# A change to a kernel

A Trainium2 kernel in raw Bass. Each change is traced through the code before it is run; then its result is given, and at the end why.

## The inputs

From the reference program:

~~~python
kernel_name = 'mk_conv_attn_hybrid_d2_conv_nhwc1024_r4_ac42e3'
~~~

The reference program's inputs, by name, type and shape:

~~~text
x: float32 [16, 16, 16, 256]
L0_conv_t: float32 [16]
L0_conv_weights1: float32 [16, 16, 16, 2]
L0_conv_ke_weights: float32 [4, 8, 32]
L0_conv_ke_bias: float32 [1, 1, 32]
L1_attn_W_q: float32 [256, 256]
L1_attn_W_k: float32 [256, 256]
L1_attn_W_v: float32 [256, 256]
L1_attn_W_o: float32 [256, 256]
L1_ffn_router_w: float32 [256, 8]
L1_ffn_w_fc: float32 [8, 256, 1024]
L1_ffn_w_proj: float32 [8, 1024, 256]
~~~

## The kernel

This version passes the check below. Parts that the changes do not touch are left out, as marked.

~~~python
from contextlib import ExitStack
import numpy as np
import concourse.bass as bass
from concourse import mybir
F32 = mybir.dt.float32
BF16 = mybir.dt.bfloat16
F32R = mybir.dt.float32r
I32 = mybir.dt.int32
ALU = mybir.AluOpType
ACT = mybir.ActivationFunctionType
AX_X = mybir.AxisListType.X
P = 128
B, HT, WI, D = 16, 16, 16, 256
TOK = B * HT * WI
SEQ = HT * WI
NT = TOK // P
DH = D // P
# ... lines 18 to 22 left out
CB = B // CHUNKS
CT = CB * DH
GN_EPS, LN_EPS = 1e-5, 1e-5
E, DFF = 8, 1024
FC = DFF // P
PICKS = 2
BATCHES = (0, 4), (4, 4), (8, 4), (12, 4)
# ... lines 30 to 32 left out
RIDE = 2 * E
VW = D + RIDE
WHERE = 3 * P
# ... lines 36 to 42 left out
ROW_W, ROW_ID = D, D + E
ROW = D + E + 1
REGION = TOK + GS
LATE = 3
RESIDENT = E - LATE
# ... lines 48 to 51 left out
assert (EARLY * SEQ * PICKS * RESIDENT // E - RESIDENT * (GS - 1) + GS - 1) // GS >= AHEAD
# ... lines 53 to 58 left out
TWO_PI = 2.0 * np.pi
PI_LOW = 3.1415925
def two_pi_parts():
    parts, rest = [], TWO_PI
    for _ in range(3):
        step = 2.0 ** (np.floor(np.log2(rest)) - 8)
        parts.append(float(np.floor(rest / step) * step))
        rest -= parts[-1]
    return parts + [float(np.float32(rest))]
# ... lines 68 to 70 left out
def split(a, parts):
    ends = np.cumsum(parts)
    return [a[:, int(end - n):int(end)] for end, n in zip(ends, parts)]
def constants():
# ... lines 75 to 99 left out
    return {
        "dft": dft.astype(f), "masks": masks.astype(f), "group": np.concatenate([np.kron(np.eye(P // 8), np.full((8, 8), 1 / n)) for n in (16, 8 * SEQ)], axis=1).astype(f),
# ... lines 102 to 104 left out
def hybrid_block(nc, x_tok_d, x_ch_d, time_in_d, conv_in_d, w_in_d, attn_in_d, w_ffn_d, c_ident_d, c_idft_d, c_fill_d,
                 c_ids_d, c_numbers_d, out_d, slots_d):
    with ExitStack() as ctx:
# ... lines 108 to 110 left out
        def place(area, name, shape, dt=F32):
            at = filled.setdefault(area, AREAS[area][0])
            size = -(-int(np.prod(shape[1:])) * 4 // 32) * 32
            assert at + size <= AREAS[area][1], (area, name)
            filled[area] = at + size
            return nc.alloc_sbuf_tensor_at(name, shape, dt, offset=start + at)
        EXPERT = (DH * DFF + FC * D) * 4
# ... lines 118 to 123 stand in the diff
            "always": (0, ALWAYS_BYTES),
            "softmax": (ALWAYS_BYTES, ALWAYS_BYTES + Z_BYTES),
            "h_low": (ALWAYS_BYTES, ALWAYS_BYTES + Z_BYTES),
            "ffn": (ALWAYS_BYTES + Z_BYTES, weights_at),
            "weights": (weights_at, end),
# ... lines 129 to 135 stand in the diff
        def tl(name, shape, dt=F32):
            return place("tail", name, shape, dt)
        def cv(name, shape, dt=F32):
            return place("conv", name, shape, dt)
        def ff(name, shape, dt=F32):
            return place("ffn", name, shape, dt)
        def ps(name):
            return ctx.enter_context(nc.psum_tensor(name, [P, 512], F32))
        def sem(name):
            return ctx.enter_context(nc.semaphore(name))
        ident = place("always", "ident", [P, P])
        slot_w = place("always", "slot_w", [P, GROUPS, 2])
        slot_id = place("always", "slot_id", [P, GROUPS, 2], I32)
        table = place("always", "table", [P, 4, GROUPS], I32)
        order = place("always", "order", [P, E], I32)
        add_id = place("always", "add_id", [P, 2], I32)
        warm = place("always", "warm", [P, 1])
# ... lines 153 to 185 left out
        zr = at("zr", [P, NG, B, HT])
        zi = at("zi", [P, NG, B, HT])
        at("between", [P, 24])
        x = at("x", [P, NT, D])
        power = tl("power", [P, 6])
        attn_in = tl("attn_in", [P, sum(ATTN_PARTS)])
        ident_in, causal, counting, experts, router = split(attn_in[:, :], ATTN_PARTS)
        counting = counting.rearrange("p (n q) -> p n q", n=2)
        ranks, regions = experts[:, 0:E], experts[:, E:2 * E]
        router = router.rearrange("p (h e) -> p h e", h=DH)
# ... lines 196 to 202 stand in the diff
        g_t = tl("g_t", [P, DH, SEQ])
        v_b = [place(area, f"v_b{n}", [P, 2, VW]) for n, area in enumerate(("tail", "attention"))]
        causal_16 = at("causal_16", [P, P], BF16)
        ident_16 = at("ident_16", [P, P], BF16)
        ids = at("ids", [P, NT], I32)
        fill = place("sent", "fill", [P, 2, ROW])
        rows = place("sent", "rows", [P, NT, ROW])
# ... lines 210 to 215 left out
        p_b = place("softmax", "p_b", [P, 3 * P])
        p_t = place("softmax", "p_t", [P, 3 * P])
# ... lines 218 to 232 left out
        before = tl("before", [P, E * BT])
# ... lines 234 to 237 left out
        slot = place("always", "slot", [P, PICKS, NT], I32)
        tail_f = tl("tail_f", [P, E])
        tail = place("always", "tail", [P, E], I32)
        numbers = place("always", "numbers", [P, FULL, E])
# ... lines 242 to 249 left out
        counts = place("always", "counts", [P, 5, E])
        expert_at = place("always", "expert_at", [P, E])
        region_at = place("always", "region_at", [P, E])
        steps_at = place("always", "steps_at", [P, 2, E])
        expert_step = steps_at[:, 1]
        done = place("always", "done", [P, E])
        offset = place("always", "offset", [P, 3, E + 1])
        half_units = place("always", "half_units", [P, 4, E])
        half_past = place("always", "half_past", [P, 3, HALVES, E])
        half_plan = place("always", "half_plan", [P, 5, HALVES])
        w_ffn = place("weights", "w_ffn", [P, E, DH * DFF + FC * D])
        h_low = [place("h_low", "h_lo0", [P, FC // 2, GS], F32R)]
# ... lines 262 to 272 left out
        psT1, psT2, psG, psV, psS, psP, psO, psI = banks = [ps(n) for n in (
            "psT1", "psT2", "psG", "psV", "psS", "psP", "psO", "psI")]
        ld_emb, ld_qkvo, ld_conv, ld_attn, ld_ident, ld_idft = (
            sem(n) for n in ("ld_emb", "ld_qkvo", "ld_conv", "ld_attn", "ld_ident", "ld_idft"))
        ld_x = [sem("ld_x_first"), sem("ld_x_rest")]
        ld_xc = [sem(f"ld_xc{c}") for c in range(CHUNKS)]
        emb_step, emb_ready, sin_ready, temb_mm, temb_step, temb_ready = (
            sem(n) for n in ("emb_step", "emb_ready", "sin_ready", "temb_mm", "temb_step", "temb_ready"))
        mix_built, wabs_step, wabs_ready, norm_mm, inv_step, inv_ready = (
            sem(n) for n in ("mix_built", "wabs_step", "wabs_ready", "norm_mm", "inv_step", "inv_ready"))
        qkvo_mm, qkvo_ready = sem("qkvo_mm"), sem("qkvo_ready")
        gn_raw, gn_stats, gn_mm, gn_sq, gn_var, gn_sd, gn_inv, gn_rs, gn_done, gn_done_dve = (
            sem(n) for n in ("gn_raw", "gn_stats", "gn_mm", "gn_sq", "gn_var", "gn_sd", "gn_inv", "gn_rs", "gn_done", "gn_done_dve"))
        dft_mm, z_ready, mix_mm, spec_ready = (sem(n) for n in ("dft_mm", "z_ready", "mix_mm", "spec_ready"))
        idft_step, idft_ready = sem("idft_step"), sem("idft_ready")
        spec_upper, idft_mm, x1_ready, xn_ready = (
            sem(n) for n in ("spec_upper", "idft_mm", "x1_ready", "xn_ready"))
        colsum_mm, route_w, vot_mm, vot_ready, ride_mm, ride_ready = (
# ... lines 291 to 296 stand in the diff
            sem(n) for n in ("mask_ready", "nmax_ready", "probs_ready", "pt_mm", "pt_ready", "pv_mm", "rinv_ready"))
        x2_ready, xn2_ready, ride_read, logits_ready, gap_scaled = (
            sem(n) for n in ("x2_ready", "xn2_ready", "ride_read", "logits_ready", "gap_scaled"))
        power_ready = sem("power_ready")
        ld_route, ld_numbers, ids_ready, pick_step, ones_ready = (
            sem(n) for n in ("ld_route", "ld_numbers", "ids_ready", "pick_step", "ones_ready"))
        pool_passed, dve_passed, sp_passed, act_passed = (
            sem(n) for n in ("pool_passed", "dve_passed", "sp_passed", "act_passed"))
        top_step, gap_ready, ratio_ready, weights_ready, before_ready = (
            sem(n) for n in ("top_step", "gap_ready", "ratio_ready", "weights_ready", "before_ready"))
        where_mm, where_read, slot_step, slot_ready = (
            sem(n) for n in ("where_mm", "where_read", "slot_step", "slot_ready"))
        stored_first, stored_next, stored_late, stored_last = (sem(n) for n in ("stored_first", "stored_next", "stored_late", "stored_last"))
        scattered_early, scattered_ending = sem("scattered_early"), sem("scattered_ending")
        spec_lower = sem("spec_lower")
        wabs_summed, exp_loaded = sem("wabs_summed"), sem("exp_loaded")
        known_added, known_mm, known_read, known_step, order_ready, first_step, first_ready, sorted_ready, located, row_ready = (
            sem(n) for n in ("known_added", "known_mm", "known_read", "known_step", "order_ready", "first_step", "first_ready", "sorted_ready", "located", "row_ready"))
        carry_ready = sem("carry_ready")
        half_step, halves_ready = sem("half_step"), sem("halves_ready")
        counts_mm, plan_step, plan_ready, filled_up, idle_stored = (
            sem(n) for n in ("counts_mm", "plan_step", "plan_ready", "filled_up", "idle_stored"))
        ld_w = sem("ld_w")
        xg_loaded, xg_t_mm, x_hi_ready, x_lo_ready, meta_read, up_mm, gelu_done, h_hi_ready, h_ready = (
            sem(n) for n in ("xg_loaded", "xg_t_mm", "x_hi_ready", "x_lo_ready", "meta_read", "up_mm", "gelu_done", "h_hi_ready", "h_ready"))
        fc_hi_ready, fc_lo_ready, pj_hi_ready, down_mm, y_ready, id_ready, y_added = (
            sem(n) for n in ("fc_hi_ready", "fc_lo_ready", "pj_hi_ready", "down_mm", "y_ready", "id_ready", "y_added"))
        pj_lo_ready = [sem(f"pj_lo_ready{a}") for a in range(2)]
        def gn_tile(c, n):
            at = (c * CB + n // DH) * SEQ
            return xc[:, n % DH, at:at + SEQ]
        def mix_bank(half, og):
            return (psS, psP, psO, (psI, psT1)[half])[og]
# ... lines 330 to 334 left out
        def on(b):
            return not isinstance(b, int) or 0 <= b < B
        def later(b):
            return not isinstance(b, int) or b > 0
        def weights_in(eng, n):
# ... lines 340 to 342 left out
            eng.dma_start(w_ffn[:, (n + LATE) % E, :],
# ... lines 344 to 368 left out
        def batch_at(last_and):
            return [j for j, (b, n) in enumerate(BATCHES) if b + n - 1 == last_and]
        def batch_of(b):
            return max(j for j, (first, n) in enumerate(BATCHES) if first <= b)
        def tiles_in(j):
            return 2 * BATCHES[j][1]
        def norms_in(k):
            return (0 if on(k - 2) else 2), (4 if on(k + 2) else 2)
        def counts_in(j):
            bank, at = (psI, 0) if j == len(BATCHES) - 1 else (psP, WHERE)
            return bank[:, at:at + E * tiles_in(j)]
# ... lines 380 to 387 left out
        def hidden_in(g, c):
            return (psG, psV, psT2, psT1)[c][:, :].rearrange("p (f n) -> p f n", f=2)[:, :, 0:parts_of(g) * P]
# ... lines 390 to 407 left out
        def _(sp):
# ... lines 409 to 418 left out
            for n, at in enumerate((slice(0, NT // 4), slice(NT // 4, NT))):
                sp.dma_start(x[:, at, :], x_tok_d.rearrange("(n p) d -> p n d", p=P)[:, at, :]).then_inc(ld_x[n], 16)
# ... lines 421 to 430 left out
            def store(b, landed):
                sp.wait_ge(x2_ready, b * 2 + 2)
                sp.dma_start(out_d[bass.ds(b * SEQ, SEQ)].rearrange("(s p) d -> p s d", p=P),
# ... lines 434 to 442 left out
            def gather(g):
                if g:
                    sp.wait_ge(xg_t_mm, g)
                    sp.wait_ge(meta_read, 2 * g)
                load_group(sp, g)
# ... lines 448 to 451 left out
            gather(0)
# ... lines 453 to 455 left out
            gather(1)
            gathered(1)
            weights_in(sp, 2)
            store(B - 1, stored_last)
            gather(2)
            gathered(2)
            weights_in(sp, 3)
# ... lines 463 to 474 stand in the diff
            sp.wait_ge(idle_stored, 16)
            gather(AHEAD)
            gathered(AHEAD)
            sp.wait_ge(xn2_ready, 2 * B)
            sp.wait_ge(pv_mm, B)
            for n in range(RESIDENT, E):
                weights_in(sp, n)
            sp.wait_ge(y_added, added_before(GROUPS))
        @block.gpsimd
        def _(pool):
# ... lines 485 to 510 left out
            nc.gpsimd.tensor_tensor(idft_parts[MC:2 * MC, :], idft[:, :], idft_parts[0:MC, :].bitcast(F32),
                                    ALU.subtract).then_inc(idft_ready, 1)
# ... lines 513 to 515 left out
            def root(k):
                first, end = norms_in(k)
                end += 2 if end == 4 else 0
                pool.wait_ge(var_ready, k + 3)
                nc.gpsimd.tensor_tensor(roots[:, k + 2, first:end], ve[:, first:end], power[:, first:end],
# ... lines 521 to 531 left out
            def pool_slot(k):
                if on(k - 2) or on(k + 2):
# ... lines 534 to 547 left out
            def add(g):
                n = parts_of(g)
                if later(g):
# ... lines 551 to 561 left out
            def proj_lower(g, halves=range(2)):
                planned(pool, g)
                e = pool.value_load(table[0:1, 0, bass.ds(g, 1)], min_val=0, max_val=E - 1)
                for a in halves:
                    pool.wait_ge(pj_hi_ready, g * 2 + a + 1)
                    nc.gpsimd.tensor_tensor(
                        pj_lo[:, 4 * a:4 * a + 4, :],
                        w_ffn[:, bass.ds(e, 1), (2 + a) * DFF:(3 + a) * DFF].rearrange("p a (c d) -> p (a c) d", d=D),
                        pj_hi[:, 4 * a:4 * a + 4, :].bitcast(F32), ALU.subtract).then_inc(pj_lo_ready[a], 1)
# ... lines 571 to 591 left out
        def _(act):
# ... lines 593 to 615 left out
            normalised(2, range(5, CT))
            normalised(3, range(CT - GN_BY_DVE))
            act.wait_ge(temb_ready, 1)
            nc.scalar.activation(tpow[:, :], tabs[:, :], ACT.Exp, scale=-1.0).then_inc(exp_loaded, 1)
            def copy(out, src, done, **kw):
                nc.scalar.activation(out, src, ACT.Copy, **kw).then_inc(done, 1)
            def normed_in(b):
# ... lines 623 to 629 stand in the diff
            def probs_out(b):
                act.wait_ge(pt_mm, b + 1)
                if later(b):
                    act.wait_ge(pv_mm, b)
                copy(p_t[:, :], psP[:, 0:3 * P], pt_ready)
            def values(b):
                act.wait_ge(v_mm, b + 1)
# ... lines 637 to 639 left out
                for s, bank in enumerate((psV, psT2)):
                    copy(v_b[b % 2][:, s, :], bank[:, 0:VW], v_ready)
            def pick_ratio(j):
                act.wait_ge(gap_scaled, j + 1)
                if later(j):
# ... lines 645 to 647 left out
            def softmax(b):
                act.wait_ge(nmax_ready, b + 1)
                if later(b):
# ... lines 651 to 656 left out
            def upper_spec(p):
                if p > 1:
                    act.wait_ge(idft_mm, 2 * p - 2)
                this = spec[:, p * 2 * SEQ:(p + 1) * 2 * SEQ]
                copy(spec_parts[0:MC, p % 2, :], this, spec_upper)
                copy(spec_parts[MC:2 * MC, p % 2, :], this, spec_upper)
# ... lines 663 to 668 left out
            def first_table():
                act.wait_ge(located, 1)
                copy(table[:, 0, 0:AHEAD], first_at[:, :], first_ready, bias=float(LATE))
                copy(table[:, 2, 0:AHEAD], first_at[:, :], first_ready, scale=16.0, bias=16.0)
# ... lines 673 to 679 left out
            def act_slot(k):
                if k == B:
                    x_upper(0)
                if on(k - 1):
# ... lines 684 to 689 left out
                    for j in batch_at(k - 4):
                        pick_ratio(j)
                if on(k):
                    keys_in(k)
                if on(k + 1):
                    if later(k + 1):
                        act.wait_ge(t1_mm, k + 1)
# ... lines 697 to 702 stand in the diff
                    proj_upper(0, 0)
                    for j in batch_at(k - 4):
                        pick_ratio(j)
                    gelu(0, 0)
                    act.wait_ge(stored_next, 16 * (EARLY + 5 - STORED_FIRST))
                    cast(0, 0)
                if on(k):
                    values(k)
                if on(k + 1):
                    normed_in(k + 1)
                if on(k - 3) and k < B:
# ... lines 714 to 716 left out
                if k % 2 == 0 and on(k + 4):
                    upper_spec(k // 2 + 2)
                if k == EARLY + 4:
                    act.wait_ge(sorted_ready, 1)
                    copy(order[:, :], expert_at[:, :], order_ready)
                    copy(region_at[:, :], expert_at[:, :], order_ready, scale=float(REGION))
# ... lines 723 to 733 left out
            def fc_upper(g, par, parts=range(DH), known=None):
# ... lines 735 to 738 left out
                for a in parts:
                    copy(fc_hi[par][:, a, :], w_ffn[:, bass.ds(e, 1), a * DFF:(a + 1) * DFF].rearrange("p a f -> p (a f)"),
                         fc_hi_ready)
            def proj_upper(g, a):
                e = expert_of(g)
                if later(g):
                    act.wait_ge(down_mm, g * 2 + a - 1)
                copy(pj_hi[:, 4 * a:4 * a + 4, :],
                     w_ffn[:, bass.ds(e, 1), (2 + a) * DFF:(3 + a) * DFF].rearrange("p a (c d) -> p (a c) d", d=D),
                     pj_hi_ready)
            def x_upper(g):
                act.wait_ge(xg_t_mm, g + 1)
                if later(g):
                    act.wait_ge(up_mm, g * 4)
                n = parts_of(g) * P
                copy(x_hi[:, :, 0:n], rows_bank(g)[:, :].rearrange("p (h n) -> p h n", h=DH)[:, :, 0:n], x_hi_ready)
# ... lines 755 to 758 left out
            def outputs(g):
                act.wait_ge(down_mm, g * 2 + 2)
                if later(g):
                    act.wait_ge(y_added, added_before(g))
                n = parts_of(g)
                for s, bank in enumerate((psP, psO)[:n]):
                    nc.scalar.activation(y[:, s, :], bank[:, 0:D], ACT.Copy,
                                         scale=slot_w[:, bass.ds(g, 1), s]).then_inc(y_ready, 2 // n)
            def cast(g, c):
                act.wait_ge(gelu_done, g * 4 + c + 1)
                copy(h_hi[:, 2 * c:2 * c + 2, :], hidden_in(g, c), h_hi_ready)
# ... lines 770 to 776 left out
            def act_group(g, par):
# ... lines 778 to 816 left out
                        outputs(g - 1)
                    gelu(g, 2)
                    gelu(g, 3)
                if g_on(g + 1) and not relieved(g):
                    x_upper(g + 1)
                if g_on(g + 2) and not (isinstance(g, int) and g + 2 <= AHEAD):
                    load_planned(g + 2)
                if g_on(g + 1):
# ... lines 825 to 831 stand in the diff
            copy(g_t[:, :, :], psT2[:, :], vot_ready)
            act.wait_ge(ride_mm, 1)
            nc.scalar.activation(vo_w[:, :, D:D + E], psT1[:, 0:DH * E].rearrange("p (h e) -> p h e", h=DH),
                                 ACT.Copy).then_inc(ride_ready, 1)
            run_attention(act, act_slot)
            run_groups(act, act_group)
            outputs(GROUPS - 1)
        @block.vector
        def _(dve):
            steps = [0]
            def link(ins):
                steps[0] += 1
# ... lines 844 to 849 stand in the diff
            dve.wait_ge(ld_emb, 16)
            a, turns, near = ang[:, 0, :], ang[:, 1, :], ang[:, 2, :]
            link(v.tensor_scalar(a, t_row[:, :], angles[:, 0:1], None, ALU.mult))
            link(v.tensor_scalar(turns, a, 1 / TWO_PI, MAGIC, ALU.mult, ALU.add))
            link(v.tensor_scalar(turns, turns, MAGIC, None, ALU.subtract))
            for turn in two_pi_parts():
                link(v.scalar_tensor_tensor(a, turns, -turn, a, ALU.mult, ALU.add))
            link(v.tensor_scalar(a, a, PI_LOW, -PI_LOW, ALU.min, ALU.max))
# ... lines 858 to 869 left out
            def time_weights():
                dve.wait_ge(temb_mm, 1)
                for c in range(2):
                    v.tensor_scalar(temb[:, c, :], psT1[:, c * HT:(c + 1) * HT], bias[:, c:c + 1], None,
# ... lines 874 to 888 left out
            def gn_variance(c):
                dve.wait_ge(gn_mm, c + 1)
                bank = gn_bank(c)
                v.tensor_copy(gmu[:, c, :], bank[:, CT:2 * CT]).then_inc(gn_sq, 1)
                dve.wait_ge(gn_sq, 2 * c + 1)
                v.tensor_tensor(gsq[:, c, :], bank[:, CT:2 * CT], gmu[:, c, :], ALU.mult).then_inc(gn_sq, 1)
                dve.wait_ge(gn_sq, 2 * c + 2)
                v.scalar_tensor_tensor(gvar[:, c, :], bank[:, 0:CT], GN_EPS, gsq[:, c, :], ALU.add,
                                       ALU.subtract).then_inc(gn_var, 1)
# ... lines 898 to 954 left out
            def sums_inverse(b):
                dve.wait_ge(probs_ready, b * 2 + 2)
                if later(b):
                    dve.wait_ge(logits_ready, b)
                v.reciprocal(rinv[:, :], rsum[:, :]).then_inc(rinv_ready, 1)
            def attn_out(b):
# ... lines 961 to 963 left out
                for s in range(2):
                    v.scalar_tensor_tensor(x_in[:, s, :], (psO, psT1)[s][:, 0:D], rinv[:, s:s + 1], x_in[:, s, :],
# ... lines 966 to 971 left out
            def variances(k):
                first, end = norms_in(k)
                dve.wait_ge(stats_ready, sum(on(n - 2) + on(n + 2) for n in range(-2, k + 1)))
                for n in range(first, end):
# ... lines 976 to 978 left out
                ins = v.tensor_scalar(ve[:, first:end], mv[:, first:end, 1], LN_EPS, None, ALU.add)
                if end == 4:
                    ins = v.tensor_scalar(ve[:, 4:6], mv[:, 2:4, 1], LN_EPS, None, ALU.add)
                ins.then_inc(var_ready, 1)
            def shifts(k):
                first, end = norms_in(k)
                dve.wait_ge(roots_ready, k + 3)
                v.scalar_tensor_tensor(shift[:, k + 2, first:end], mv[:, first:end, 0], -1.0, roots[:, k + 2, first:end],
                                       ALU.mult, ALU.mult).then_inc(shift_ready, 1)
            def normalise(b, k):
                alone(xn2_ready, 2 * b)
# ... lines 990 to 994 left out
            def highest(b):
                dve.wait_ge(s_mm, b + 1)
                if later(b):
# ... lines 998 to 1002 left out
            def ride_in(b):
                dve.wait_ge(v_ready, 2 * b + 2)
                v.tensor_tensor(ride[:, :, :], v_b[b % 2][:, :, D + E:VW], wide(roots[:, b, 4:6]), ALU.mult).then_inc(ride_read, 1)
            def logits_in(b):
                dve.wait_ge(ride_read, b + 1)
                at = 2 * (b - BATCHES[batch_of(b)][0])
                for s, bank in enumerate((psO, psT1)):
                    ins = v.scalar_tensor_tensor(logits[:, at + s, :], bank[:, D:D + E], rinv[:, s:s + 1], ride[:, s, :],
                                                 ALU.mult, ALU.add)
                ins.then_inc(logits_ready, 1)
            def pick(j, n):
# ... lines 1014 to 1033 left out
                if n == 1:
                    if later(j):
                        dve.wait_ge(ratio_ready, j)
                    v.tensor_tensor(gap[:, every], best[:, 1, every], best[:, 0, every], ALU.subtract).then_inc(gap_ready, 1)
# ... lines 1038 to 1043 left out
            def count_picks(j):
# ... lines 1045 to 1047 left out
                done = [3 * j]
                def then(ins):
                    done[0] += 1
                    ins.then_inc(before_ready, 1)
                    dve.wait_ge(before_ready, done[0])
                if later(j):
# ... lines 1054 to 1060 left out
                done[0] += 1
                dve.wait_ge(before_ready, done[0])
# ... lines 1063 to 1131 left out
            def order_counts():
# ... lines 1133 to 1135 left out
                known_then(v.tensor_tensor(expert_step[:, 0:E - 1], expert_at[:, 1:E], expert_at[:, 0:E - 1], ALU.subtract))
# ... lines 1137 to 1143 left out
            def first_ones():
                v.memset(done[:, :], 0.0).then_inc(first_step, 1)
# ... lines 1146 to 1148 left out
            def first_counts():
                first_then(v.tensor_scalar(first_groups, known_key[:, 0:RESIDENT], 1.0 / GS, (0.5 - GS / 2) / GS, ALU.mult, ALU.add))
                first_then(v.tensor_scalar(first_groups, first_groups, MAGIC, None, ALU.add))
                first_then(v.tensor_scalar(first_groups, first_groups, MAGIC, None, ALU.subtract))
# ... lines 1153 to 1157 left out
            def first_rows():
                some, n = slice(0, RESIDENT - 1), RESIDENT
                jump = steps_at[:, 0, some]
                first_then(v.tensor_copy(done[:, 0:1], first_ends[:, 0:1]))
                first_then(v.tensor_tensor(done[:, 1:n], first_ends[:, 1:n], first_ends[:, 0:n - 1], ALU.subtract))
                first_then(v.tensor_scalar(jump, expert_step[:, some], float(REGION), None, ALU.mult))
                first_then(v.scalar_tensor_tensor(jump, done[:, some], -float(GS), jump, ALU.mult, ALU.add))
                first_then(v.tensor_tensor(first_sum[:, :, :, some], first_past[:, :, some].unsqueeze(1).broadcast_to([P, 2, AHEAD, n - 1]),
                                           steps_at[:, :, some].unsqueeze(2).broadcast_to([P, 2, AHEAD, n - 1]), ALU.mult))
                first_then(v.tensor_reduce(first_plan[:, :, :], first_sum[:, :, :, some], AX_X, ALU.add))
                v.scalar_tensor_tensor(first_plan[:, 0, :], first_numbers, float(GS), first_plan[:, 0, :],
                                       ALU.mult, ALU.add).then_inc(row_ready, 1)
            def lower_spec(p):
                dve.wait_ge(spec_upper, 2 * p + 2)
                if p > 1:
                    dve.wait_ge(idft_mm, 2 * p - 2)
# ... lines 1174 to 1179 stand in the diff
                        alone(known_mm, 1)
                    where_in(j)
                    if j == KNOWN:
                        known_in()
                if on(k - 3) or on(k + 1):
                    shifts(k - 1)
                if on(k - 2):
                    alone(x2_ready, 2 * k - 2)
                    statistics(k - 2, 0)
                if not on(k + 2) and on(k - 2):
# ... lines 1190 to 1202 left out
                if k == B - 1:
                    alone(spec_upper, B)
                    fc_lower(0, 0, expert_of(0), range(0, 1))
                if on(k - 1):
# ... lines 1207 to 1216 left out
                if on(k + 2):
                    conv_out(k + 2)
                    alone(x1_ready, k + 3)
                    statistics(k + 2, 2)
                if on(k + 2):
# ... lines 1222 to 1228 left out
                    spec_of(1, 3)
                if on(k - 1):
                    attn_out(k - 1)
                if k == EARLY + 4:
                    first_counts()
                if k == B - 1:
                    fc_lower(0, 0, expert_of(0), range(1, DH))
# ... lines 1236 to 1241 stand in the diff
                    logits_in(k - 1)
                if k % 2 == 0 and on(k + 4):
                    lower_spec(k // 2 + 2)
                if k == EARLY + 2:
                    first_ones()
                if k == EARLY + 5:
                    first_rows()
# ... lines 1249 to 1257 left out
            n_slots, n_groups, ends, ones, whole = (counts[:, n] for n in range(5))
# ... lines 1259 to 1269 left out
            def plan_groups():
# ... lines 1271 to 1276 left out
                step(v.tensor_scalar(n_groups, n_groups, MAGIC, None, ALU.subtract))
            def plan_ends():
                step(v.tensor_tensor(n_groups, n_groups, done[:, :], ALU.subtract))
                step(v.tensor_tensor_scan(whole, ones, n_groups, 0.0, ALU.mult, ALU.add))
                step(v.tensor_scalar(ends, whole, float(REST), None, ALU.min))
                step(v.scalar_tensor_tensor(jump, done[:, :], float(GS), region_at[:, :], ALU.mult, ALU.add))
                step(v.tensor_scalar(off[:, 0:1], jump[:, 0:1], -1.0, None, ALU.mult))
                step(v.scalar_tensor_tensor(off[:, 1:E], ends[:, 0:E - 1], float(GS), jump[:, 1:E], ALU.mult, ALU.subtract))
                step(v.memset(off[:, E:E + 1], -BIG))
                step(v.tensor_tensor(jump, off[:, 1:E + 1], off[:, 0:E], ALU.subtract))
# ... lines 1287 to 1293 left out
            def plan_row_table():
                step(v.scalar_tensor_tensor(plan[:, 0, :], numbers[:, 0:REST, 0], float(GS), plan[:, 0, :], ALU.mult, ALU.subtract))
                step(v.tensor_scalar(plan[:, 0, :], plan[:, 0, :], off[:, 0:1], None, ALU.subtract))
# ... lines 1297 to 1307 left out
            def plan_weight_table():
                step(v.tensor_scalar(plan[:, 3, :], plan[:, 2, :], float(RESIDENT), float(-E), ALU.is_ge, ALU.mult))
                step(v.scalar_tensor_tensor(plan[:, 3, :], plan[:, 2, :], float(LATE), plan[:, 3, :], ALU.add, ALU.add))
# ... lines 1311 to 1322 left out
            def half_counts():
                half(v.tensor_scalar(units, n_slots, 1.0 / UNIT, 63.5 / UNIT, ALU.mult, ALU.add))
                half(v.tensor_scalar(units, units, MAGIC, None, ALU.add))
                half(v.tensor_scalar(units, units, MAGIC, None, ALU.subtract))
                half(v.tensor_copy(twice[:, 0:1], ends[:, 0:1]))
                half(v.tensor_tensor(twice[:, 1:E], ends[:, 1:E], ends[:, 0:E - 1], ALU.subtract))
                half(v.tensor_tensor(twice, twice, done[:, :], ALU.add))
                half(v.tensor_scalar(twice, twice, 2.0, None, ALU.mult))
                half(v.tensor_tensor(left, units, twice, ALU.subtract))
                half(v.tensor_scalar(left, left, 0.0, None, ALU.max))
            def half_ends_in():
                half(v.tensor_tensor_scan(half_ends, ones, left, 0.0, ALU.mult, ALU.add))
                half(v.tensor_tensor(left, left, half_ends, ALU.subtract))
# ... lines 1336 to 1342 left out
                half(v.tensor_tensor(next_h, next_h, past_h, ALU.subtract))
# ... lines 1344 to 1349 left out
            def half_weights():
                half(v.tensor_tensor(base_h, next_h, expert_at[:, :].unsqueeze(1).broadcast_to([P, HALVES, E]), ALU.mult))
                half(v.tensor_reduce(expert, base_h, AX_X, ALU.add))
                half(v.tensor_copy(table[:, 3, FULL:GROUPS], expert))
                half(v.tensor_reduce(position, past_h, AX_X, ALU.add))
                half(v.tensor_scalar(position, position, float(E - 1), None, ALU.min))
                half(v.tensor_scalar(weights_of, position, float(RESIDENT), float(-E), ALU.is_ge, ALU.mult))
                half(v.scalar_tensor_tensor(weights_of, position, float(LATE), weights_of, ALU.add, ALU.add))
                half(v.tensor_copy(table[:, 0, FULL:GROUPS], weights_of))
                half(v.tensor_scalar(landed, position, 16.0, 16.0, ALU.mult, ALU.add))
# ... lines 1360 to 1367 stand in the diff
                    lower(fc_lo[par][:, a, :], w_ffn[:, bass.ds(e, 1), a * DFF:(a + 1) * DFF].rearrange("p a f -> p (a f)"),
                          fc_hi[par][:, a, :], fc_lo_ready)
            def x_lower(g):
                dve.wait_ge(x_hi_ready, g + 1)
                n = parts_of(g) * P
                lower(x_lo[:, :, 0:n], rows_bank(g)[:, :].rearrange("p (h n) -> p h n", h=DH)[:, :, 0:n], x_hi[:, :, 0:n], x_lo_ready)
            def hidden(g, c):
                dve.wait_ge(gelu_done, g * 4 + c + 1)
# ... lines 1376 to 1379 left out
                lower(h_low[c // 2][:, c % 2 * 2:c % 2 * 2 + 2, 0:n], h, h_hi[:, 2 * c:2 * c + 2, 0:n], h_ready)
            def proj_lower(g, halves):
                e = expert_of(g)
                for a in halves:
                    dve.wait_ge(pj_hi_ready, g * 2 + a + 1)
                    lower(pj_lo[:, 4 * a:4 * a + 4, :],
                          w_ffn[:, bass.ds(e, 1), (2 + a) * DFF:(3 + a) * DFF].rearrange("p a (c d) -> p (a c) d", d=D),
                          pj_hi[:, 4 * a:4 * a + 4, :], pj_lo_ready[a])
            def slot_meta(g):
                at = dve.value_load(table[0:1, 3, bass.ds(g, 1)], min_val=0, max_val=E - 1) + ROW_W
                n = parts_of(g)
                alone(xg_loaded, g * 16 + 16)
                v.tensor_copy(slot_w[:, bass.ds(g, 1), 0:n].rearrange("p a s -> p s a"), xg[:, 0:n, bass.ds(at, 1)]).then_inc(meta_read, 1)
                v.tensor_copy(slot_id[:, bass.ds(g, 1), 0:n].rearrange("p a s -> p s a"),
                              xg[:, 0:n, ROW_ID:ROW_ID + 1].bitcast(I32)).then_inc(meta_read, 1)
            def between(g, c):
# ... lines 1396 to 1409 left out
                if g == 0 and c == 1:
                    pick(last, 0)
                    alone(stored_late, 32)
                    alone(xn2_ready, 2 * B - 2)
                if g == 1 and c == 1:
                    alone(counts_mm, 1)
# ... lines 1416 to 1470 left out
                    hidden(g, 1)
                    slot_meta(g + 1)
                    hidden(g, 2)
                    hidden(g, 3)
                    x_lower(g + 1)
            dve.wait_ge(spec_ready, WI)
            lower_spec(0)
# ... lines 1478 to 1483 stand in the diff
            statistics(B - 1, 0)
            variances(B + 1)
            run_groups(dve, dve_group)
        @block.tensor
        def _(pe):
            mm = nc.tensor.matmul
            pe.wait_ge(ld_emb, 16)
            pe.wait_ge(sin_ready, 1)
            mm(psT1[:, 0:HT], temb_rw[:, :], emb[:, :], start=True, stop=True)
            mm(psT1[:, HT:2 * HT], temb_iw[:, :], emb[:, :], start=True, stop=True).then_inc(temb_mm, 1)
            pe.wait_ge(ld_conv, 16)
            def group_means(c):
# ... lines 1496 to 1498 left out
                bank = gn_bank(c)
                for n in range(2):
                    mm(bank[:, 0:2 * CT], group[:, 0, :], gst[:, c, :, 3 * n:3 * n + 2].rearrange("p n k -> p k n"),
                       start=(n == 0), stop=False)
                mm(bank[:, 0:CT], group[:, 1, :], gst[:, c, :, 2], start=False, stop=False)
                mm(bank[:, 0:CT], group[:, 1, :], gst[:, c, :, 5], start=False, stop=True).then_inc(gn_mm, 1)
            def fold(w, m, bank):
                for a in range(DH):
                    for e in range(DH):
                        ins = mm(bank[:, a * D:(a + 1) * D], w[:, e, a * P:(a + 1) * P], m[:, e, :],
                                 start=(e == 0), stop=(e == DH - 1))
                ins.then_inc(qkvo_mm, 1)
            def spectra(half, groups=range(NG)):
                cols = slice(half * SEQ // 2, (half + 1) * SEQ // 2)
                for g in groups:
                    for j in range(4):
                        for hh in range(DH):
                            ins = mm(banks[g][32 * j:32 * j + 32, cols], dft[:, hh, :],
                                     xc[:, hh, :].rearrange("p (n i) -> p i n", i=WI)[:, 4 * g + j, cols],
                                     start=(hh == 0), stop=(hh == DH - 1))
# ... lines 1519 to 1524 left out
            for og in range(NG):
                ins = mm(psI[:, og * HT:(og + 1) * HT],
# ... lines 1527 to 1540 left out
            def mix_of(half, og):
                if half:
                    pe.wait_ge(spec_ready, min(4 * og + 4, 12))
                if half and og == NG - 1:
                    pe.wait_ge(ride_ready, 1)
                for g in range(NG):
                    for n, (w, z) in enumerate(((mix_r, zr), (mix_i, zi))):
                        if og == 0:
                            pe.wait_ge(z_ready, 2 * g + n + 1)
                        ins = mm(mix_bank(half, og)[:, 0:B // 2 * HT],
# ... lines 1551 to 1559 left out
            def idft_of(b):
# ... lines 1561 to 1563 left out
                if later(b):
                    pe.wait_ge(x1_ready, b)
                at = b % 2 * SEQ
                for s in range(2):
                    ins = mm(psI[:, s * D:(s + 1) * D], spec_parts[:, p % 2, at + s * P:at + (s + 1) * P], idft_parts[:, :],
                             start=True, stop=True)
                ins.then_inc(idft_mm, 1)
            def transposes(b):
# ... lines 1572 to 1577 stand in the diff
                                                  xn[:, s, hh * P:(hh + 1) * P], ident[:, :])
# ... lines 1579 to 1597 stand in the diff
                pe.wait_ge(before_ready, 3 * j + 3)
                if j:
                    pe.wait_ge(where_read, j)
                pe.wait_ge(pt_ready, min(sum(BATCHES[j]) + 2, B))
                if j == len(BATCHES) - 1:
                    pe.wait_ge(x_lo_ready, 1)
                bank = counts_in(j)
                mm(bank, counting[:, 0, :], picked[:, 0:t, :].rearrange("p t e -> p e t"), start=True, stop=False)
                mm(bank, counting[:, 1, :], before[:, 0:E * t], start=False, stop=True).then_inc(where_mm, 1)
            def scores(b):
                pe.wait_ge(gt_ready, b + 1)
                if later(b):
# ... lines 1610 to 1612 left out
                for s in range(2):
                    block = psS[:, s * P:(2 * s + 1) * P]
                    q = [g_t[:, hh, s * P:(s + 1) * P] for hh in range(DH)]
                    keys = [xn_t[b % 2][:, hh, 0:(s + 1) * P] for hh in range(DH)]
                    mm(block, q[0], keys[0], start=True, stop=False)
                    mm(block[:, s * P:(s + 1) * P], ident_16[:, :], causal_16[:, :], start=False, stop=False)
                    ins = mm(block, q[1], keys[1], start=False, stop=True)
                ins.then_inc(s_mm, 1)
            def probs_t(b):
                pe.wait_ge(probs_ready, b * 2 + 2)
                if later(b):
# ... lines 1624 to 1631 left out
            def attend(b):
                pe.wait_ge(pt_ready, b + 1)
                pe.wait_ge(v_ready, 2 * b + 2)
                if later(b):
                    pe.wait_ge(logits_ready, b)
                here = v_b[b % 2][:, :, 0:D + E]
                mm(psO[:, 0:D + E], p_t[:, 0:P], here[:, 0, :], start=True, stop=True)
                mm(psT1[:, 0:D + E], p_t[:, P:2 * P], here[:, 0, :], start=True, stop=False)
                mm(psT1[:, 0:D + E], p_t[:, 2 * P:3 * P], here[:, 1, :], start=False, stop=True).then_inc(pv_mm, 1)
            def count_known():
                pe.wait_ge(known_added, 1)
# ... lines 1643 to 1649 stand in the diff
                if on(k):
                    query_keys(k)
                    values(k)
                if k == B:
                    up(0, 0, range(0, 1))
                if on(k - 1):
                    probs_t(k - 1)
                if k == B:
                    up(0, 0, range(1, 2))
                if on(k + 2):
# ... lines 1660 to 1666 left out
                if on(k + 1):
                    transposes(k + 1)
                if on(k - 1):
# ... lines 1670 to 1672 left out
                if on(k):
# ... lines 1674 to 1678 left out
            def riders():
                pe.wait_ge(vot_ready, 1)
                pe.wait_ge(route_w, 1)
                for hh in range(DH):
                    for a in range(DH):
                        ins = mm(psT1[:, hh * E:(hh + 1) * E], g_t[:, a, hh * P:(hh + 1) * P], vo_w[:, a, D + E:VW],
                                 start=(a == 0), stop=(a == DH - 1))
                ins.then_inc(ride_mm, 1)
            def count_all():
                pe.wait_ge(carry_ready, 1)
                mm(counts_bank(), counting[:, 1, :], carry[:, :], start=True, stop=True).then_inc(counts_mm, 1)
            def three(w_hi, w_lo, m_hi, m_lo):
                return (w_hi, m_hi), (w_hi, m_lo), (w_lo, m_hi)
            def x_transposes(g):
                pe.wait_ge(xg_loaded, g * 16 + 16)
                if later(g):
# ... lines 1695 to 1697 left out
                for hh in range(DH):
                    for s in range(parts_of(g)):
                        ins = nc.tensor.transpose(rows_bank(g)[:, hh * GS + s * P:hh * GS + (s + 1) * P],
                                                  xg[:, s, hh * P:(hh + 1) * P], ident[:, :])
                ins.then_inc(xg_t_mm, 1)
            def up(g, par, chunks=range(FC // 2)):
                pe.wait_ge(x_lo_ready, g + 1)
                for f in range(2 * chunks[0], 2 * chunks[-1] + 2):
                    c = f // 2
                    if c == 1 and not later(g):
                        pe.wait_ge(v_ready, 2 * B)
                    if c == 3 and not later(g):
                        pe.wait_ge(logits_ready, B)
                    if f % 2 == 0 and later(g):
                        pe.wait_ge(h_ready, g * 4 + c - 3)
                    n = 0
                    for w, m in three(fc_hi[par], fc_lo[par], x_hi, x_lo):
                        for hh in range(DH):
                            if f == 0 and w is fc_hi[par] and n < DH:
                                pe.wait_ge(fc_hi_ready, g * 2 + hh + 1)
                            if f == 0 and w is fc_lo[par]:
                                pe.wait_ge(fc_lo_ready, g * 2 + hh + 1)
                            ins = mm(hidden_in(g, c)[:, f % 2, :], w[:, hh, f * P:(f + 1) * P], m[:, hh, 0:parts_of(g) * P],
# ... lines 1721 to 1724 left out
            def down(g):
                if later(g):
# ... lines 1727 to 1729 left out
                for f in range(FC):
# ... lines 1731 to 1734 left out
                    for s, bank in enumerate((psP, psO)[:parts_of(g)]):
                        for n, (w, m) in enumerate(three(h_hi[:, f], low_of(f), pj_hi, pj_lo)):
                            ins = mm(bank[:, 0:D], w[:, s * P:(s + 1) * P], m[:, f, :],
# ... lines 1738 to 1753 left out
            fold(wv, wo_t, psT1)
            fold(wq, wk, psG)
            for hh in range(DH):
                ins = mm(psV[:, 0:E], counting[:, 1, :], router[:, hh, :], start=(hh == 0), stop=(hh == DH - 1))
            ins.then_inc(colsum_mm, 1)
            mix_of(1, 0)
            pe.wait_ge(qkvo_ready, 1)
            for a in range(DH):
                for hh in range(DH):
                    ins = nc.tensor.transpose(psT2[:, a * SEQ + hh * P:a * SEQ + (hh + 1) * P],
                                              vo_w[:, hh, a * P:(a + 1) * P], ident[:, :])
# ... lines 1765 to 1813 left out
~~~

## The check

Each version is built for the chip and then run in the instruction-level simulator with its race detector on. The run must end, and the outputs must be finite and agree with the reference within bounds. A version can fail by a data race, a semaphore race, a deadlock, NaN or inf, wrong values, a read of memory that it has not written, or a refusal by the build. The simulator fills memory that was never written with NaN and refuses most reads of bytes that still belong to an earlier tile.

## Change 1, to the kernel above

~~~diff
--- before.py
+++ after.py
@@ -118,6 +118,7 @@
         ALWAYS_BYTES = 5216
         Z_BYTES = NG * B * HT * 4
         SENT_BYTES = 36064
+        PARTS_BYTES = 4 * DH * D * 4 + 2 * DH * VW * 4
         end = (nc.sbuf_usable_end - start - 64) // 32 * 32
         weights_at = end - E * EXPERT
         AREAS = {
@@ -129,7 +130,8 @@
             "attention": (ALWAYS_BYTES, weights_at),
             "tail": (weights_at, weights_at + LATE * EXPERT - SENT_BYTES),
             "sent": (weights_at + LATE * EXPERT - SENT_BYTES, weights_at + LATE * EXPERT),
-            "conv": (weights_at + LATE * EXPERT, end),
+            "conv": (weights_at + LATE * EXPERT, end - PARTS_BYTES),
+            "parts": (end - PARTS_BYTES, end),
         }
         def at(name, shape, dt=F32):
             return place("attention", name, shape, dt)
@@ -196,7 +198,9 @@
         spec = at("spec", [MC, TOK])
         spec_parts = at("spec_parts", [3 * MC, 2, 2 * SEQ], F32R)
         idft_parts = at("idft_parts", [3 * MC, D], F32R)
-        qk_w = at("qk_w", [P, DH, D])
+        qk_hi, qk_lo = (place("parts", n, [P, DH, D], F32R) for n in ("qk_hi", "qk_lo"))
+        vo_hi, vo_lo = (place("parts", n, [P, DH, VW], F32R) for n in ("vo_hi", "vo_lo"))
+        xn_hi, xn_lo = (place("parts", n, [P, DH, SEQ], F32R) for n in ("xn_hi", "xn_lo"))
         vo_w = at("vo_w", [P, DH, VW])
         xn = at("xn", [P, 2, D])
         xn_t = [at(f"xn_t{n}", [P, DH, SEQ]) for n in range(2)]
@@ -291,6 +295,8 @@
             sem(n) for n in ("colsum_mm", "route_w", "vot_mm", "vot_ready", "ride_mm", "ride_ready"))
         stats_ready, mv_ready, var_ready, roots_ready, shift_ready = (
             sem(n) for n in ("stats_ready", "mv_ready", "var_ready", "roots_ready", "shift_ready"))
+        qk_lower, vo_upper, vo_lower, xn_upper, xn_lower = (
+            sem(n) for n in ("qk_lower", "vo_upper", "vo_lower", "xn_upper", "xn_lower"))
         t1_mm, xnt_ready, g_mm, gt_ready, v_mm, v_ready, s_mm = (
             sem(n) for n in ("t1_mm", "xnt_ready", "g_mm", "gt_ready", "v_mm", "v_ready", "s_mm"))
         mask_ready, nmax_ready, probs_ready, pt_mm, pt_ready, pv_mm, rinv_ready = (
@@ -463,12 +469,12 @@
             gather(3)
             gathered(3)
             weights_in(sp, 4)
-            gather(4)
             sp.wait_ge(plan_ready, 1)
             for e in range(E):
                 at_row = sp.value_load(tail[0:1, e:e + 1], min_val=e * REGION, max_val=e * REGION + TOK)
                 sp.dma_start(slots_d[bass.ds(at_row, GS)].rearrange("(s p) r -> p s r", p=P),
                              fill[:, :, :]).then_inc(filled_up, 16)
+            gather(4)
             gather(5)
             planned(sp, AHEAD)
             slots_there(sp)
@@ -623,7 +629,11 @@
                 act.wait_ge(t1_mm, b + 1)
                 if b > 1:
                     act.wait_ge(s_mm, b - 1)
+                if later(b):
+                    act.wait_ge(v_mm, b)
                 copy(xn_t[b % 2][:, :, :], psG[:, :], xnt_ready)
+                act.wait_ge(xnt_ready, b + 1)
+                copy(xn_hi[:, :, :], xn_t[b % 2][:, :, :], xn_upper)
             def keys_in(b):
                 act.wait_ge(g_mm, b + 1)
                 copy(g_t[:, :, :], psG[:, :], gt_ready, scale=float(D) ** -0.5)
@@ -697,6 +707,10 @@
                     normalise(k + 1, k, 2, xn, xn_ready)
                 if on(k - 1):
                     probs_out(k - 1)
+                if k == -1:
+                    act.wait_ge(ride_ready, 1)
+                    act.wait_ge(route_w, 1)
+                    copy(vo_hi[:, :, :], vo_w[:, :, :], vo_upper)
                 if k == B:
                     normalise(k - 3, k, 0, rows[:, 2 * k - 6:2 * k - 4, :], xn2_ready)
                     act.wait_ge(stored_first, 16 * (STORED_FIRST + 1))
@@ -825,7 +839,7 @@
                     proj_upper(g + 1, 0)
             act.wait_ge(spec_ready, WI)
             upper_spec(0)
-            for n, (w, bank) in enumerate(((vo_w, psT1), (qk_w, psG))):
+            for n, (w, bank) in enumerate(((vo_w, psT1), (qk_hi, psG))):
                 act.wait_ge(qkvo_mm, n + 1)
                 nc.scalar.activation(w[:, :, 0:D], bank[:, :].rearrange("p (h d) -> p h d", h=DH), ACT.Copy).then_inc(qkvo_ready, 1)
             act.wait_ge(vot_mm, 1)
@@ -844,6 +858,8 @@
                 ins.then_inc(emb_step, 1)
                 dve.wait_ge(emb_step, steps[0])
             v = nc.vector
+            def lower(out, whole, upper, done):
+                v.tensor_tensor(out, whole, upper.bitcast(F32), ALU.subtract).then_inc(done, 1)
             def alone(s, value):
                 dve.wait_ge(s, value)
                 dve.sem_inc(dve_passed, 1)
@@ -1174,6 +1190,11 @@
                 this = spec[:, p * 2 * SEQ:(p + 1) * 2 * SEQ]
                 v.tensor_tensor(spec_parts[2 * MC:, p % 2, :], this, spec_parts[0:MC, p % 2, :].bitcast(F32),
                                 ALU.subtract).then_inc(spec_lower, 1)
+            def normed_lower(b):
+                if later(b):
+                    alone(v_mm, b)
+                dve.wait_ge(xn_upper, b + 1)
+                lower(xn_lo[:, :, :], xn_t[b % 2][:, :, :], xn_hi[:, :, :], xn_lower)
             def dve_slot(k):
                 for j in batch_at(k - 4):
                     if j == KNOWN:
@@ -1236,6 +1257,11 @@
                     conv_rows_gone(dve)
                     dve.sem_inc(dve_passed, 1)
                     x_lower(0)
+                if k == -1:
+                    dve.wait_ge(vo_upper, 1)
+                    lower(vo_lo[:, :, :], vo_w[:, :, :], vo_hi[:, :, :], vo_lower)
+                if on(k + 1):
+                    normed_lower(k + 1)
                 if on(k):
                     highest(k)
                 if on(k - 1):
@@ -1360,8 +1386,6 @@
                 v.tensor_copy(table[:, 2, FULL:GROUPS], landed).then_inc(halves_ready, 1)
             def expert_of(g):
                 return dve.value_load(table[0:1, 0, bass.ds(g, 1)], min_val=0, max_val=E - 1)
-            def lower(out, whole, upper, done):
-                v.tensor_tensor(out, whole, upper.bitcast(F32), ALU.subtract).then_inc(done, 1)
             def fc_lower(g, par, e, parts=range(DH)):
                 for a in parts:
                     dve.wait_ge(fc_hi_ready, g * 2 + a + 1)
@@ -1478,6 +1502,8 @@
             dve.wait_ge(colsum_mm, 1)
             v.scalar_tensor_tensor(vo_w[:, :, D + E:VW], psV[:, 0:E].unsqueeze(1).broadcast_to([P, DH, E]), -1.0 / D, router,
                                    ALU.mult, ALU.add).then_inc(route_w, 1)
+            dve.wait_ge(qkvo_ready, 2)
+            lower(qk_lo[:, :, :], psG[:, :].rearrange("p (h d) -> p h d", h=DH), qk_hi[:, :, :], qk_lower)
             dve.wait_ge(ld_x[0], 16)
             run_attention(dve, dve_slot)
             alone(x2_ready, 2 * B)
@@ -1572,6 +1598,8 @@
                 pe.wait_ge(xn_ready, b * 2 + 2)
                 if later(b):
                     pe.wait_ge(gt_ready, b)
+                else:
+                    pe.wait_ge(qk_lower, 1)
                 for hh in range(DH):
                     for s in range(2):
                         ins = nc.tensor.transpose(psG[:, hh * SEQ + s * P:hh * SEQ + (s + 1) * P],
@@ -1579,19 +1607,22 @@
                 ins.then_inc(t1_mm, 1)
             def query_keys(b):
                 pe.wait_ge(xnt_ready, b + 1)
+                pe.wait_ge(xn_lower, b + 1)
                 for a in range(DH):
-                    for hh in range(DH):
-                        ins = mm(psG[:, a * SEQ:(a + 1) * SEQ], qk_w[:, hh, a * P:(a + 1) * P], xn_t[b % 2][:, hh, :],
-                                 start=(hh == 0), stop=(hh == DH - 1))
+                    for n, (w, m) in enumerate(three(qk_hi, qk_lo, xn_hi, xn_lo)):
+                        for hh in range(DH):
+                            ins = mm(psG[:, a * SEQ:(a + 1) * SEQ], w[:, hh, a * P:(a + 1) * P], m[:, hh, :],
+                                     start=(n == 0 and hh == 0), stop=(n == 2 and hh == DH - 1))
                 ins.then_inc(g_mm, 1)
             def values(b):
                 pe.wait_ge(xnt_ready, b + 1)
                 if later(b):
                     pe.wait_ge(v_ready, 2 * b)
                 for s, bank in enumerate((psV, psT2)):
-                    for hh in range(DH):
-                        ins = mm(bank[:, 0:VW], xn_t[b % 2][:, hh, s * P:(s + 1) * P], vo_w[:, hh, :],
-                                 start=(hh == 0), stop=(hh == DH - 1))
+                    for n, (w, m) in enumerate(three(xn_hi, xn_lo, vo_hi, vo_lo)):
+                        for hh in range(DH):
+                            ins = mm(bank[:, 0:VW], w[:, hh, s * P:(s + 1) * P], m[:, hh, :],
+                                     start=(n == 0 and hh == 0), stop=(n == 2 and hh == DH - 1))
                 ins.then_inc(v_mm, 1)
             def count_before(j):
                 t = tiles_in(j)
@@ -1643,7 +1674,9 @@
                 mm(psP[:, KNOWN_AT:KNOWN_AT + E], counting[:, 1, :], carry_known[:, :], start=True, stop=True).then_inc(known_mm, 1)
             def pe_slot(k):
                 if k == 0:
-                    pe.wait_ge(qkvo_ready, 2)
+                    pe.wait_ge(qk_lower, 1)
+                    pe.wait_ge(vo_upper, 1)
+                    pe.wait_ge(vo_lower, 1)
                     pe.wait_ge(mask_ready, 2)
                 if k == 1:
                     pe.wait_ge(spec_ready, 2 * WI)
~~~

### Trace

1. Hunks in order.
 - PARTS_BYTES and a new area "parts" are cut from the end of "conv".
 - `qk_w` leaves "attention"; `qk_hi/lo`, `vo_hi/lo`, `xn_hi/lo` (F32R) arrive in "parts".
 - Five semaphores: `qk_lower`, `vo_upper`, `vo_lower`, `xn_upper`, `xn_lower`.
 - SP: `gather(4)` moves behind `plan_ready` and the eight fill stores.
 - ACT: `normed_in` gains a `v_mm` wait and a copy to `xn_hi`; slot -1 copies `vo_hi`; psG goes to `qk_hi`.
 - DVE: `lower` is defined earlier; `normed_lower`, `vo_lo` and `qk_lo` are new.
 - PE: `transposes(0)` waits on `qk_lower`; `query_keys` and `values` become three products; slot 0 has new waits.

2. Space. VW = 256 + 16 = 272. PARTS_BYTES = 4·2·256·4 + 2·2·272·4 = 8192 + 4352 = 12544. Tenants: four of 2048 and two of 2176, all multiples of 32, sum 12544, an exact fit. The "conv" area is 5·16384 = 81920 bytes and becomes 69376. Its full tenant list is left out, so that sum cannot be formed; `place` asserts on it.

3. What else uses those bytes? EXPERT = (2·1024 + 8·256)·4 = 16384, so "parts" lies wholly inside expert slot 7. `weights_in(n)` fills slot (n+3)%8, so only n = 4 touches it. That call follows `gather(3)`, which waits `xg_t_mm` ≥ 3, the transposes of group 2. Those come after all attention matmuls on PE, and the Trainium skill's TensorE page says matmuls complete in program order. PE had also waited for `xn_lower` 16, `vo_lower` and `qk_lower`, which cover the last DVE and ACT accesses. The overwrite is ordered. Loads for n = 2, 3 go to slots 5 and 6.

4. `qk_hi`/`qk_lo`. ACT waits `qkvo_mm` 2, writes `qk_hi` from psG, and increments `qkvo_ready` to 2. DVE waits 2, then reads psG and `qk_hi`. One PSUM input and one SBUF input are legal for VectorE. Could PE overwrite psG meanwhile? After `fold(wq, wk, psG)` the printed writes go to psV, psT2, psT1 and the mix banks psS/psP/psO/psI/psT1. The next psG write is `transposes(0)`, held by `pe.wait_ge(qk_lower, 1)`. No bank conflict appears.

5. Can that DVE wait hang? DVE has passed `colsum_mm`, which PE issues after both folds. ACT needs only `spec_ready` 16, already reached by DVE, and `qkvo_mm`. Nothing there waits for a later DVE step. Closed by the order of ACT's loop ahead of `run_attention`.

6. `vo_hi` in slot -1. Columns 0:256 come from ACT (`qkvo_ready` 1, seen by PE before the `vot_mm` transposes, hence before `riders`). Columns 256:264 come with `ride_ready`, 264:272 with `route_w`. ACT waits on the last two, and the first is upstream through `vot_mm` and `ride_mm`. All 272 columns are written before the read. DVE waits `vo_upper` 1 before forming `vo_lo`, and PE waits for both in slot 0, before the first `values`.

7. First trip, b = 0, slot -1. ACT normalises tile 0, copies `vo_hi`, then waits `t1_mm` 1. PE `transposes(0)` needs `xn_ready` 2 and `qk_lower` 1, both available. ACT copies `xn_t[0]`, waits `xnt_ready` 1, copies `xn_hi`; `xn_upper` = 1. DVE waits 1 and writes `xn_lo`; `xn_lower` = 1. In slot 0 PE waits `xnt_ready` 1 and `xn_lower` 1. The read after write on ACT has its semaphore wait.

8. Middle trip, b = 5, slot 4. Is the single `xn_hi` overwritten early? ACT waits `v_mm` 5, the end of `values(4)`; `query_keys(4)` came before it on PE, and PE had waited `xn_lower` 5, so DVE's read of the old `xn_hi` is finished too. DVE's `alone(v_mm, 5)` guards `xn_lo`. For `xn_t[1]`, last read by DVE at b = 3: ACT waits `s_mm` 4, from `scores(3)`, which follows `query_keys(3)` and its `xn_lower` 4. Ordered.

9. Does DVE blocking in `normed_lower(k+1)` create a cycle? It needs ACT's `normed_in(k+1)`, hence PE `transposes(k+1)`, hence `xn_ready` and `gt_ready` from ACT in the same slot. Those depend on `shifts(k-1)` and `conv_out(k+2)`, both ahead of `normed_lower` on DVE. ACT before `normed_in` runs `keys_in`, `normalise`, `probs_out(k-1)`, `values(k)`; `probs_out` needs `pt_mm` and an older `pv_mm`. `highest(k)`, now behind, feeds a softmax for `scores(k)`, which printed ACT code does not show before `normed_in`. `lower_spec` also stands behind, yet its product is for a later idft.

10. `pick_ratio(j)` in ACT slot k precedes `normed_in(k+1)` and waits `gap_scaled`. Could the gap come from DVE after `normed_lower`? `where_in(j)`, for the same `batch_at(k-4)`, stands at the head of DVE's slot and consumes the counts of picks, so picks of j appear to come earlier. Some DVE `pick` call sites are left out; no cycle shows.

11. Last trip, b = 15, slot 14: `v_mm` 15 is available, `xn_lower` becomes 16, and `query_keys(15)` in slot 15 consumes it. `on(16)` is false, so no wait is left unmatched. `dve_passed` gains increments, and no printed line waits on it.

12. Matmul groups. `three` gives hi·hi, hi·lo, lo·hi. `start` holds only at n = 0, hh = 0 and `stop` only at n = 2, hh = 1: six matmuls per group. In psG the a = 0 group closes before a = 1 clears the bits, so no partial sum is lost. Widths are 256 and 272, within one bank. F32R outputs are written by ACT and DVE as in the expert parts. The dropped lo·lo term is second order; a flipped top-2 choice would need a near tie.

13. `gather(4)`. It now waits for `plan_ready` 1. Is that met without group 4? Group 4's rows are needed by `slot_meta(4)` and `x_x`-stage transposes during group 3.

14. Correcting that name: the PE stage is `x_transposes(4)`. The wait for the counts, `alone(counts_mm, 1)`, stands at `g == 1 and c == 1`. `gather(4)` already waited `xg_t_mm` 4 and `meta_read` 8, reached in group 2. The exact increment of `plan_ready` is left out; old code required it before `gather(5)`. A hang needs it to fall after `slot_meta(4)`, which printed lines do not show. Fills write only from `tail`, whose padding rows must be absent from the early groups' full rows, and the old order did not wait for `gather(4)` to land before the fills either; the first `AHEAD` groups are asserted full.

15. Weighing. No fault is certain. The riskiest new access is the single `xn_hi`/`xn_lo` reuse, closed by `act.wait_ge(v_mm, b)` and `alone(v_mm, b)` with `pe.wait_ge(xn_lower, b + 1)`. What remains open is the unseen `plan_ready` position and the conv tenants. A pass is forecast.

Verdict before the run: it passes the check (chance of passing: 80 in 100).

### Result

The version passed the check. It also gave the right result on a Trainium2 chip.

## Why change 1 passed

A near version failed with a data race:

~~~text
PsumBankConflict: PSUM bank conflict (core 0): DVE READ(psG) and the earlier Activation READ(psG) both use PSUM bank 2, partitions 0-31, and nothing orders them: the earlier instruction is Activation instruction #47 and engine DVE is only synchronized with Activation instructions through #46.
Prior Instruction I-1741 : ACT Activation out=[dt.float32@xn_t0_99_set:[[512, 128], [1, 512]]] in=[dt.float32@psG_set:[[512, 128], [1, 512]], 0, 1, 0] func=ActivationFunctionType.Copy  update:S[xnt_ready]++1
[cut]
~~~

From that version to this one:

~~~diff
--- before.py
+++ after.py
@@ -632,6 +632,7 @@
                 if later(b):
                     act.wait_ge(v_mm, b)
-                copy(xn_hi[:, :, :], psG[:, :], xn_upper)
                 copy(xn_t[b % 2][:, :, :], psG[:, :], xnt_ready)
+                act.wait_ge(xnt_ready, b + 1)
+                copy(xn_hi[:, :, :], xn_t[b % 2][:, :, :], xn_upper)
             def keys_in(b):
                 act.wait_ge(g_mm, b + 1)
@@ -1194,5 +1195,5 @@
                     alone(v_mm, b)
                 dve.wait_ge(xn_upper, b + 1)
-                lower(xn_lo[:, :, :], psG[:, :].rearrange("p (h n) -> p h n", h=DH), xn_hi[:, :, :], xn_lower)
+                lower(xn_lo[:, :, :], xn_t[b % 2][:, :, :], xn_hi[:, :, :], xn_lower)
             def dve_slot(k):
                 for j in batch_at(k - 4):
~~~

The fragile place is the pair of copies in `normed_in`, together with DVE's `lower` in `normed_lower`. In the near version ACT read psG twice: first for `xn_hi`, which increments `xn_upper`, then for `xn_t`, which increments `xnt_ready`. DVE waited only for `xn_upper` and then read psG itself. The message shows that state: DVE is synchronized through Activation #46, while #47, the `xn_t0` copy with `update:S[xnt_ready]++1`, still reads psG. #46 is likely the `xn_hi` copy. The rule comes from the message and the Trainium skill's PSUM page: two engines on one bank and quadrant collide, reads against reads included.

Here ACT reads psG once, for `xn_t`. It then runs `act.wait_ge(xnt_ready, b + 1)` and makes `xn_hi` from `xn_t[b % 2]` in SBUF. DVE's `lower(xn_lo[:, :, :], xn_t[b % 2][:, :, :], xn_hi[:, :, :], xn_lower)` does not touch psG, so that conflict has no second party. The order of the two copies also makes `xn_upper` imply that `xn_t` is written. PE waits for `xn_lower` in `query_keys(b)`, ahead of the `s_mm` that lets ACT reuse the buffer. The other new DVE read of psG, for `qk_lo`, waits for `qkvo_ready` 2, and `transposes(0)` waits for `qk_lower`.

The trace in hindsight. The steps that decided it are 7 and 8: the semaphore chain of the first trip and the reuse of `xn_hi`, `xn_lo` and `xn_t`, all of which recount correctly. Step 4 tested psG only for `qk_lo`. No step noted that DVE stays off psG in `normed_lower`, so the near version's risk was passed over.

Step 9 is false in "Those depend on `shifts(k-1)` and `conv_out(k+2)`": slot k normalises tile k+1, whose `conv_out(k+1)` ran in slot k-1. Step 14 itself corrects step 13's "`x_x`-stage".

Steps 3, 9, 10 and 14 rested partly on left-out lines: PE's slot order, the softmax and `pick` places, the `plan_ready` increment and the full early groups. The result settles the conv space, the position of `gather(4)` and the absence of a deadlock in this run.

To carry over. When a change adds a second engine as reader of a PSUM bank, check that its wait covers the first engine's last read of that bank, not just the read that produced its own operand. If it reads an SBUF copy instead, check that the awaited semaphore implies the copy is written.
